# A change to a kernel

A Trainium2 kernel in raw Bass. Each change is traced through the code before it is run; then its result is given, and at the end why.

## The inputs

From the reference program:

~~~python
kernel_name = 'mk_gps_d1_gnn_r8_a1f707'
~~~

The reference program's inputs, by name, type and shape:

~~~text
x: float32 [1250, 512]
src: int32 [40000]
dst: int32 [40000]
edge_attr_20: float32 [40000, 20]
edge_attr_3: float32 [40000, 3]
edge_weight: float32 [40000]
L0_gnn_W_in2f_s: float32 [128, 128]
L0_gnn_W_in2f_v: float32 [128, 128]
L0_gnn_Wf1: float32 [20, 128]
L0_gnn_bf1: float32 [128]
L0_gnn_Wf2: float32 [128, 768]
L0_gnn_bf2: float32 [768]
L0_gnn_W1_s: float32 [256, 128]
L0_gnn_W1_v: float32 [256, 128]
L0_gnn_W2_s: float32 [128, 128]
L0_gnn_W2_v: float32 [128, 128]
L0_mix_Wq: float32 [512, 512]
L0_mix_bq: float32 [512]
L0_mix_Wk: float32 [512, 512]
L0_mix_bk: float32 [512]
L0_mix_Wv: float32 [512, 512]
L0_mix_bv: float32 [512]
L0_mix_Wo: float32 [512, 512]
L0_mix_bo: float32 [512]
L0_mix_gamma: float32 [512]
L0_mix_beta: float32 [512]
L0_ffn_router_w: float32 [8, 512]
L0_ffn_w_gate: float32 [8, 512, 1024]
L0_ffn_w_up: float32 [8, 512, 1024]
L0_ffn_w_down: float32 [8, 1024, 512]
~~~

## The kernel

This version passes the check below. Parts that the changes do not touch are left out, as marked.

~~~python
from contextlib import ExitStack
import concourse.bass as bass
from concourse import mybir
import numpy as np
F32 = mybir.dt.float32
BF16 = mybir.dt.bfloat16
I32 = mybir.dt.int32
U32 = mybir.dt.uint32
ALU = mybir.AluOpType
ACT = mybir.ActivationFunctionType
AX = mybir.AxisListType
P = 128
N, D = 1250, 512
NC_, CR = 10, 125
DJ = D // P
E = 40000
EP, EC = 125, 320
assert EP * EC == E
EF = E // P
# ... lines 20 to 28 left out
NG = -(-N // P)
TS = P // W
NB = NG * TS
assert N <= W * NB
DIV_S = 16
DIV_M = -(-2 ** DIV_S // NB)
assert N * DIV_M < 2 ** 24 and all((n * DIV_M) >> DIV_S == n // NB for n in range(N))
# ... lines 36 to 41 left out
SCOLS = -(-SMAX // P)
# ... lines 43 to 49 left out
GR = 16
GT = P // GR
ZG = -(-(NB + 1) * GT // P)
ZR = NB * GR // P
ZI = ZG + ZR
H = 8
# ... lines 56 to 62 stand in the diff
EPS = 1e-5
COLS = [(0, 500), (500, 500), (1000, 250)]
BIG = 3.0e38
C_ID, C_TRI, C_IOTA = 0, P, 2 * P
C_REV = C_IOTA + NB
C_ONE = C_REV + EX
# ... lines 69 to 79 left out
NCONST = C_DUMP + NBLK + 1
def constants():
# ... lines 82 to 85 left out
    c[:, C_REV:C_REV + EX] = EX - np.arange(EX)
# ... lines 87 to 89 left out
    c[:, C_DUMP:] = N + np.arange(P * (NBLK + 1)).reshape(P, NBLK + 1) % P
# ... lines 91 to 107 left out
class Chain:
    def __init__(self, eng, sem):
        self.eng, self.sem, self.n = eng, sem, 0
    def __call__(self, ins):
        self.n += 1
        ins.then_inc(self.sem, 1)
        self.eng.wait_ge(self.sem, self.n)
def gps_layer(nc, t, out):
    ctx = ExitStack()
    with ctx:
        def sb(name, shape, dt=F32):
            return ctx.enter_context(nc.sbuf_tensor(name, shape, dt))
        def sem(name):
            return ctx.enter_context(nc.semaphore(name))
        table = nc.dram_tensor("node_table", (N, D), F32, kind="Internal").ap()
        edge_list = nc.dram_tensor("edge_list", ((NT + ZG * GR + ZR) * P, RECW), F32, kind="Internal").ap()
        z_rows = nc.dram_tensor("z_rows", (N + P, D), F32, kind="Internal").ap()
        slot_list = nc.dram_tensor("slot_list", ((NBLK + 1) * BLK, 2), F32, kind="Internal").ap()
        acc = nc.dram_tensor("out_sums", (N + P, D), F32, kind="Internal").ap()
        psum = ctx.enter_context(nc.psum_tensor("psum", [P, 8 * 512], F32))
        bank = [psum[:, i * 512:(i + 1) * 512] for i in range(8)]
        const = sb("const", [P, NKEEP])
        ident = const[:, C_ID:C_ID + P]
        xrow = sb("xrow", [P, NC_, D])
        stats = sb("stats", [P, NC_, 6])
        mv = sb("mv", [P, NC_, 2])
        rstd = sb("rstd", [P, NC_])
        small = sb("small", [P, 4])
        st_group = sb("st_group", [1, SCOLS * P], I32)
        scratch = sb("scratch", [P, TS * SCOLS * P])
        st_tile = scratch[0:1, :].bitcast(I32).rearrange("p (j s) -> p j s", j=TS)
        passes = sb("passes", [1, 1], I32)
        perm = sb("perm", [1, NB], I32)
        pair = sb("pair", [P, 2, NC_, 2])
# ... lines 142 to 148 stand in the diff
        w1 = sb("w1", [P, 4, P])
        w2 = sb("w2", [P, 2, P])
        routw = sb("routw", [P, DJ, EX])
        passed, front_over = sem("passed"), sem("front_over")
        BY_ACT = 3
        at_a, at_v = {}, {}
        def wait_alone(eng, s, value):
            eng.wait_ge(s, value)
            eng.sem_inc(passed, 1)
# ... lines 158 to 165 left out
        with ExitStack() as inner:
            def sbi(name, shape, dt=F32):
                return inner.enter_context(nc.sbuf_tensor(name, shape, dt))
            to_i = sbi("to_i", [P, EK], I32)
            sconst = sbi("sconst", [P, NCONST - NKEEP])
            at_i = sbi("at_i", [P, EK], I32)
            at_f = sbi("at_f", [P, EK])
            bk = sbi("bk", [P, EK], BF16)
            from_i = sbi("from_i", [P, EK], I32)
# ... lines 175 to 180 left out
            place = sbi("place", [P, EK], I32)
            tri_b, sel_b, col_b = sbi("tri_b", [P, P], BF16), sbi("sel_b", [P, NB], BF16), sbi("col_b", [P, P + NB - 1], BF16)
            cnt_i, nt, off, end = sbi("edges_i", [P, 1], I32), sbi("nt", [P, 1]), sbi("off", [P, 1]), sbi("end", [P, 1])
# ... lines 184 to 186 left out
            tail_i, rest_i, zero_at = sbi("tail_i", [P, ZI], I32), sbi("rest_i", [P, ZI], I32), sbi("zero_at", [P, ZI], I32)
# ... lines 188 to 191 left out
            ns, ends, first = sbi("ns", [P, NG]), sbi("ends", [P, NG]), sbi("first", [P, NG])
# ... lines 193 to 198 left out
            dump = sbi("dump", [P, NBLK + 1, 2])
# ... lines 200 to 207 left out
            ks = sbi("ks", [P, 2, D])
            xT = sbi("xT", [P, DJ, N])
            xn = sbi("xn", [P, NC_, D])
            wq, wk, wv, wo = (sbi(n, [P, DJ, D]) for n in ("wq", "wk", "wv", "wo"))
            rows = sbi("rows", [P, 5, D])
# ... lines 213 to 216 left out
            qT = spare[:, 0:DJ * N].rearrange("p (m n) -> p m n", m=DJ)
            ke = spare[:, DJ * N:DJ * N + 2 * D].rearrange("p (a d) -> p a d", a=2)
            kt_ = sbi("kt_", [P, 2, D])
# ... lines 220 to 237 left out
            var_ready, root_done, mean_s, pe_s = (sem(n_) for n_ in ("var_ready", "norm_root", "norm_done", "turned"))
# ... lines 239 to 271 left out
            def offsets(eng, g):
                if g == 0:
                    eng.wait_ge(tabs_done, 1)
                return {(g, j): eng.value_load(perm[0:1, g * TS + j:g * TS + j + 1], min_val=0, max_val=NB - 1) for j in range(TS)}
            assert PROJ_END <= NQ
            if True:
                @block.sync
                def _(sp):
                    flat = lambda n: t[n].rearrange("p t -> (p t)")
                    main = lambda n: flat(n)[0:P * EF].rearrange("(p t) -> p t", t=EF)
                    last = lambda n: flat(n)[P * EF:E].rearrange("(p t) -> p t", t=1)
# ... lines 283 to 285 left out
                    sp.dma_start(to_i[:ELAST, EF:EK], last("src")).then_inc(load_s, 16)
# ... lines 287 to 301 left out
                    sp.dma_start(from_i[:ELAST, EF:EK], last("dst")).then_inc(load_e, 16)
# ... lines 303 to 307 left out
                    for u in range(NQ):
# ... lines 309 to 313 left out
                        if u == KEYS_IN:
# ... lines 315 to 317 left out
                            for i, n in enumerate(("bk", "bv", "bo", "gamma", "beta")):
                                sp.dma_start(rows[:, i, :], t[n].to_broadcast([P, D])).then_inc(load_m, 16)
                        if u == ZEROS_OUT:
                            sp.wait_ge(quad_mm, u)
                            sp.dma_start(z_rows[N:N + P, :], zeros[:, 0:D]).then_inc(zeros_out, 16)
                            sp.dma_start(acc[N:N + P, :], zeros[:, 0:D]).then_inc(zeros_out, 16)
                            sp.wait_ge(dump_made, 1)
                            sp.dma_start(slot_list.rearrange("(p b) o -> p (b o)", p=P), dump[:].rearrange("p b o -> p (b o)")).then_inc(zeros_out, 16)
                        if u == QUERIES_IN:
# ... lines 327 to 330 left out
                            sp.dma_start(bias[:], t["bf2"].to_broadcast([P, D])).then_inc(load_w, 16)
# ... lines 332 to 375 left out
                def _(pe):
# ... lines 377 to 438 left out
                    def kv_sums(c):
                        pe.wait_ge(v_rows, c + 1)
                        pe.wait_ge(ks_rows, c + 1)
                        for g in range(DJ):
                            ins = nc.tensor.matmul(bank[4 + g // 2][:, (g % 2) * 256:(g % 2) * 256 + P + 1], ks[:CR, c % 2, g * P:(g + 1) * P],
                                                   vs[:CR, c % 2, g, 0:P + 1], start=(c == 0 and g % 2 == 0), stop=(c == NC_ - 1),
                                                   skip_group_check=True)
# ... lines 446 to 541 left out
                def _(act):
# ... lines 543 to 547 left out
                    def copy_edges(g):
# ... lines 549 to 555 left out
                        nc.scalar.copy(fT[:, g % 2, 0:n_, :], TQ[:, 0:n_ * P].rearrange("p (i e) -> p i e", e=P)).then_inc(f_done, 1)
# ... lines 557 to 574 left out
                    def copy_table(c):
# ... lines 576 to 578 left out
                        nc.scalar.mul(tab[:CR, c % 2, :], bank[2][:CR, :], float(P) ** -0.5).then_inc(table_copied, 1)
# ... lines 580 to 597 left out
                    def copy_o(c):
# ... lines 599 to 603 left out
                        nc.scalar.copy(aoT[:, c % 2, :, :], bank[2][:, 0:DJ * CR].rearrange("p (j n) -> p j n", j=DJ)).then_inc(o_turned, 1)
# ... lines 605 to 613 left out
                    nc.scalar.copy(sel_b[:], sconst[:, C_SEL - NKEEP:C_SEL - NKEEP + NB]).then_inc(cast_s, 1)
# ... lines 615 to 642 left out
                def _(dve):
# ... lines 644 to 653 left out
                    def weights_b(g):
# ... lines 655 to 661 left out
                        nc.vector.tensor_tensor(cc[:, g % 2, 0:n_, 1:4], r[:, :, RY:RY + 3], rc[:, 0:n_].unsqueeze(2).to_broadcast([P, n_, 3]),
                                                ALU.mult).then_inc(cc_done, 1)
                    def equal(u):
# ... lines 665 to 668 left out
                        nc.vector.tensor_tensor(eq[:, u % 2, 0:n_], iota.to_broadcast([P, n_, W]),
                                                at_f[:, u * QC:u * QC + n_].unsqueeze(2).to_broadcast([P, n_, W]), ALU.is_equal).then_inc(eq_done, 1)
                    def record(u):
# ... lines 672 to 679 left out
                        nc.vector.tensor_tensor(r[:, :, RO:RDST].rearrange("p j (v w) -> p j v w", v=4),
                                                eq[:, u % 2, 0:n_].unsqueeze(2).to_broadcast([P, n_, 4, W]),
                                                cc[:, u // FG % 2, u % FG * QC:u % FG * QC + n_, :].unsqueeze(3).to_broadcast([P, n_, 4, W]), ALU.mult).then_inc(hot_done, 1)
# ... lines 683 to 692 left out
                    def ranks():
                        h_ = P // 2
# ... lines 695 to 704 left out
                    def tables():
# ... lines 706 to 734 left out
                        nc.vector.tensor_tensor(tb[:, 0:TS, :].rearrange("p j s -> p s j"), t_lo[:], t_hi[:], ALU.mult).then_inc(tabs_s, 1)
# ... lines 736 to 813 left out
                    for b in range(NB):
                        nc.vector.tensor_scalar(member[:, b, :], bk[:], float(b), None, ALU.is_equal).then_inc(member_s, 1)
# ... lines 816 to 823 left out
                    nc.vector.tensor_copy(nt[:], cnt_i[:]).then_inc(counted, 1)
# ... lines 825 to 855 left out
                    nc.vector.tensor_copy(dump[:, :, 0].bitcast(I32), sconst[:, C_DUMP - NKEEP:C_DUMP - NKEEP + NBLK + 1]).then_inc(dump_made, 1)
                    dve.wait_ge(load_e, 16 * 2)
                    for u in range(NQ + 1):
# ... lines 859 to 884 left out
                        if u in NORM_AT:
                            dve.wait_ge(root_done, 1)
                            for c in NORM_AT[u]:
                                nc.vector.tensor_scalar(xn[:CR, c, :], xrow[:CR, c, :], mv[:CR, c, 0:1], rstd[:CR, c:c + 1],
                                                        ALU.subtract, ALU.mult).then_inc(mean_s, 1)
# ... lines 890 to 893 left out
                        if u == TABS_AT:
# ... lines 895 to 897 left out
                            nc.vector.tensor_scalar(st_group[:], TAB[TS][0:1, 0:SCOLS * P], float(NG - 1), None, ALU.min).then_inc(tabs_done, 1)
# ... lines 899 to 920 left out
                    dve.sem_inc(front_over, 1)
        w_ctx = ctx.enter_context(ExitStack())
        halves = [w_ctx.enter_context(nc.sbuf_tensor(n_, [P, max(3 * DJ * HID, NG * 8 * P)], F32)) for n_ in ("shared0", "shared")]
        shared0, shared = halves
        wgate, wup, wdown = ([h_[:, i_ * DJ * HID:(i_ + 1) * DJ * HID].rearrange("p (j h) -> p j h", j=nj) for h_ in halves]
                             for i_, nj in enumerate((DJ, DJ, HM)))
        w_in_s = [sem(f"expert_loaded{u}") for u in range(2)]
# ... lines 928 to 930 left out
        with ExitStack() as agg_ctx:
            agg = shared[:, 0:NG * 8 * P].rearrange("p (g c) -> p g c", g=NG)
            with ExitStack() as edge_ctx:
# ... lines 934 to 950 left out
                if True:
                    @block.sync
                    def _(sp):
# ... lines 954 to 962 left out
                        def fetch(u, tiles):
                            for j in range(TS):
                                sp.dma_start(er[:, u, j, :], edge_list[bass.ds(tiles[j] * P, P), :]).then_inc(rec_in[u], 16)
# ... lines 966 to 976 left out
                    def _(pool):
                        n = n_passes(pool)
                        def gather(k):
                            ix = er[:, k // TS, k % TS, RDST:RDST + 1].bitcast(U32)
                            nc.gpsimd.indirect_dma_start(out=gat[:, k % G, :], out_offset=None, in_=table,
                                                         in_offset=bass.IndirectOffsetOnAxis(ap=ix, axis=0)).then_inc(gathered[k % G], 16)
# ... lines 983 to 994 left out
                    def _(act):
                        n = n_passes(act)
                        def copy_hidden(u, st):
                            act.wait_ge(turned_h, st + 1)
                            act.wait_ge(w_mm, st * TS + TS)
                            nc.scalar.copy(hT[:, u % 2, :], TP[u % 2][:]).then_inc(h_done, 1)
                        def seed(k, q):
                            if not (isinstance(q, int) and q < TS):
                                act.wait_ge(made, q * 2 - 2 * (TS - 1))
                            nc.scalar.copy(WP[k % TS][:], bias[:]).then_inc(seeded, 1)
                        def store_sums(st):
# ... lines 1006 to 1008 left out
                            nc.scalar.copy(agg[:, bass.ds(b, 1), :].rearrange("p b c -> p (b c)"), SUMS).then_inc(sums_read, 1)
                        act.sem_inc(sums_read, 1)
# ... lines 1011 to 1026 left out
                    def _(dve):
                        n = n_passes(dve)
                        def messages(k, q, st, landed):
# ... lines 1030 to 1033 left out
                            nc.vector.tensor_tensor(m[:, 0:8:7, :], g[:, 0:P].unsqueeze(1).to_broadcast([P, 2, P]),
                                                    w[:, 0:2 * P].rearrange("p (a f) -> p a f", a=2), ALU.mult).then_inc(made, 1)
                            nc.vector.tensor_tensor(m[:, 1:7, :].rearrange("p (a i) f -> p a i f", a=2),
                                                    g[:, P:D].rearrange("p (i f) -> p i f", i=3).unsqueeze(1).to_broadcast([P, 2, 3, P]),
                                                    w[:, 2 * P:4 * P].rearrange("p (a f) -> p a f", a=2).unsqueeze(2).to_broadcast([P, 2, 3, P]),
                                                    ALU.mult).then_inc(made, 1)
# ... lines 1040 to 1048 left out
                    def _(pe):
                        n = n_passes(pe)
                        def turn_hidden(u, st, landed):
                            pe.wait_ge(rec_in[u], landed)
                            for j in range(TS):
                                ins = nc.tensor.transpose(TP[u % 2][:, j * P:(j + 1) * P], er[:, u, j, 0:P], ident)
                            ins.then_inc(turned_h, 1)
                        def filters(k):
                            nc.tensor.matmul(WP[k % TS][:], hT[:, (k // TS) % 2, (k % TS) * P:(k % TS + 1) * P], wf2[:],
                                             start=False, stop=True, skip_group_check=True).then_inc(w_mm, 1)
                        def sums(u, st):
                            pe.wait_ge(made, st * (2 * TS) + 2 * TS)
                            pe.wait_ge(sums_read, st + 1)
                            for j in range(TS):
                                nc.tensor.matmul(SUMS[j * W:(j + 1) * W, 0:4 * P], er[:, u, j, RO:RO + W],
                                                 msg[:, (u % 2) * TS + j, 0:4, :].rearrange("p c f -> p (c f)"),
                                                 start=False, stop=True, skip_group_check=True)
                            for v in range(1, 4):
                                for j in range(TS):
                                    ins = nc.tensor.matmul(SUMS[j * W:(j + 1) * W, 4 * P:8 * P].rearrange("w (c f) -> w c f", f=P)[:, 0:v + 1:v, :],
                                                           er[:, u, j, RO + v * W:RO + (v + 1) * W],
                                                           msg[:, (u % 2) * TS + j, 3 + v:8:4 - v, :],
                                                           start=False, stop=(v == 3), skip_group_check=True)
                            ins.then_inc(summed, 1)
                        pe.sem_inc(w_mm, 2 * TS)
                        pe.sem_inc(summed, 2)
                        pe.wait_ge(front_over, 1)
                        for k in range(TS):
                            nc.tensor.matmul(WP[k][:], ident, wf2[:], start=True, stop=True)
                        pe.wait_ge(msg_clear, 1)
                        for k in range(2):
                            ins = nc.tensor.matmul(SUMS[:, k * 4 * P:(k + 1) * 4 * P], ident, msg[:, 0, 0:4, :].rearrange("p c f -> p (c f)"),
                                                   start=True, stop=True)
                        ins.then_inc(opened, 1)
                        for st in range(2):
                            turn_hidden(st, st, 16 * TS)
# ... lines 1085 to 1088 left out
                        with pe.Fori(0, n) as it:
                            for u in range(NU):
# ... lines 1091 to 1097 left out
                                turn_hidden((u + 2) % NU, st + 2, it * (16 * TS) + 16 * TS * (1 + (u + 2) // NU))
# ... lines 1099 to 1103 left out
            with nc.Block() as block:
                def place_sums(copy, at, i, g, half_, done):
                    src = bank[i % 4 * 2 + half_][:].rearrange("p (c j w) -> p c w j", c=4, j=TS)
                    for j in range(TS):
                        ins = copy(aggT[:].rearrange("p c (w b) -> p c w b", b=NB)[:, half_ * 4:half_ * 4 + 4, :, bass.ds(at[g, j], 1)], src[:, :, :, j:j + 1])
                    ins.then_inc(done, 1)
                @block.sync
                def _(sp):
# ... lines 1112 to 1116 left out
                    for w, view, nj in w_views:
                        sp.dma_start(w[0], view[:, 0:nj, :]).then_inc(w_in_s[0], 16)
                @block.vector
                def _(dve):
                    a, b = float(2 * P) ** -0.5, float(P) ** -0.5
                    def part(g):
                        nc.vector.tensor_tensor(agg[:, g, :], agg[:, g, :], agg[:, g - 1, :], ALU.subtract).then_inc(parted, 1)
# ... lines 1124 to 1131 left out
                    nc.vector.tensor_scalar(w1[:, 0, :], w1[:, 0, :], Y0 * a, None, ALU.mult)
                    nc.vector.tensor_scalar(w1[:, 1, :], w1[:, 1, :], a / float(np.sqrt(3.0)), None, ALU.mult)
                    nc.vector.tensor_scalar(w1[:, 2, :], w1[:, 2, :], a, None, ALU.mult)
                    nc.vector.tensor_scalar(w1[:, 3, :], w1[:, 3, :], Y0 * a, None, ALU.mult)
                    nc.vector.tensor_scalar(w2[:], w2[:], b, None, ALU.mult).then_inc(w_scaled, 1)
                @block.tensor
                def _(pe):
                    for i, g in enumerate(reversed(range(NG))):
# ... lines 1140 to 1143 left out
                        for c in range(8):
                            ins = nc.tensor.transpose(psum[:, (i % 4) * 1024 + c * P:(i % 4) * 1024 + (c + 1) * P], agg[:, g, c * P:(c + 1) * P], ident)
                        ins.then_inc(agg_turned, 1)
                @block.scalar
                def _(act):
                    for i, g in enumerate(reversed(range(NG))):
                        act.wait_ge(agg_turned, i + 1)
                        place_sums(nc.scalar.copy, at_a, i, g, 0, placed_a)
                        if g < BY_ACT:
                            place_sums(nc.scalar.copy, at_a, i, g, 1, placed_c)
            with ExitStack() as node_ctx:
                def sbn(name, shape, dt=F32):
                    return node_ctx.enter_context(nc.sbuf_tensor(name, shape, dt))
                sT = sbn("sT", [P, N])
                vT = sbn("vT", [P, 3, N])
                z = sbn("z", [P, ZB, D])
# ... lines 1160 to 1174 stand in the diff
                    "node_mm", "node_copied", "node_soft", "node_s_done", "node_s_steps"))
                g_mm, x2_done, z_done, z_turn, z_turned, l_mm = (sem(n_) for n_ in ("gnn_mm", "x2_done", "z_done", "z_turn", "z_turned", "logits_mm"))
                z_out, nchain, d_done, e_done, m_done, p_mm2 = (sem(n_) for n_ in (
                    "z_out", "node_chain", "gap_done", "gap_exp", "choices", "prefix_mm"))
                z_out = [z_out] + [sem(f"z_out{i}") for i in range(1, ZB)]
# ... lines 1180 to 1184 left out
                with nc.Block() as block:
                    @block.sync
                    def _(sp):
                        sp.dma_start(tok[:CR, :], t["token_cols"]).then_inc(tok_in, 16)
                        for w, view, nj in w_views:
                            sp.dma_start(w[1], view[:, nj:2 * nj, :]).then_inc(w_in_s[1], 16)
# ... lines 1191 to 1199 left out
                    def _(pe):
# ... lines 1201 to 1221 left out
                        def turn(c):
                            pe.wait_ge(z_done, c + 1)
                            if c >= 2:
                                pe.wait_ge(z_turned, c - 1)
                            for j in range(DJ):
                                ins = nc.tensor.transpose(bank[4 + c % 2][:, j * CR:(j + 1) * CR], z[:CR, c % ZB, j * P:(j + 1) * P],
                                                          const[:CR, C_ID:C_ID + CR])
                            ins.then_inc(z_turn, 1)
                        def logits(c):
                            pe.wait_ge(z_turned, c + 1)
                            for j in range(DJ):
                                ins = nc.tensor.matmul(bank[6][:CR, c * EX:(c + 1) * EX], zc[:, c % 2 * DJ + j, :], routw[:, j, :],
# ... lines 1234 to 1239 left out
                        for c in range(NC_ + 2):
                            if c + 2 < NC_:
                                second_layer(c + 2)
                            if 1 <= c <= NC_:
                                turn(c - 1)
# ... lines 1245 to 1249 left out
                        by_e = mtot[:CR].rearrange("p c e -> p e c")
                        nc.tensor.matmul(bank[5][:, 0:NC_ * EX], const[:CR, C_ONE:C_ONE + P], by_e, start=True, stop=True).then_inc(p_mm2, 1)
                        nc.tensor.matmul(bank[7][:CR, 0:NC_ * EX], const[:CR, C_TRI:C_TRI + CR], by_e, start=True, stop=True).then_inc(p_mm2, 1)
                    @block.scalar
                    def _(act):
                        nc.scalar.preload_act_table_set("natural_log_exp_and_others")
                        def layer(k):
                            n0, nn = COLS[k]
                            for o in range(OUTS):
# ... lines 1259 to 1261 left out
                                if o:
                                    nc.scalar.copy(vT[:, o - 1, n0:n0 + nn], ps).then_inc(n_copied, 1)
# ... lines 1264 to 1273 left out
                        def copy_turned(c):
                            act.wait_ge(z_turn, c + 1)
                            if c >= 2:
                                act.wait_ge(l_mm, c - 1)
                            nc.scalar.copy(zc[:, c % 2 * DJ:(c % 2 + 1) * DJ, :], bank[4 + c % 2][:, 0:DJ * CR].rearrange("p (j n) -> p j n", j=DJ)).then_inc(z_turned, 1)
# ... lines 1279 to 1286 left out
                        for c in range(NC_):
                            if c + 1 < NC_:
                                root(c + 1)
                            if c >= 1:
                                copy_turned(c - 1)
                            if c == AT:
                                layer(2)
                        copy_turned(NC_ - 1)
                        act.wait_ge(d_done, 1)
                        nc.scalar.activation(dd[:CR, :], dd[:CR, :], ACT.Exp).then_inc(e_done, 1)
                    @block.vector
                    def _(dve):
                        link = Chain(dve, nchain)
# ... lines 1300 to 1305 stand in the diff
                        nc.vector.tensor_copy(tok_b[:CR], tok_2[:CR])
                        for k in range(2):
                            nc.vector.tensor_copy(pair[:CR, k, :, 0].bitcast(I32), tok[:CR, :])
                        def soft(k):
                            n0, nn = COLS[k]
                            dve.wait_ge(s_soft, k + 1)
                            nc.vector.scalar_tensor_tensor(sT[:, n0:n0 + nn], s_r[:, 0:nn], LOG2, s_l[:, 0:nn],
                                                           ALU.subtract, ALU.add).then_inc(s_done, 1)
                        def residual(c):
                            dve.wait_ge(g_mm, c + 1)
                            ps = bank[2 + c % 2][:CR, :]
                            xs, xv = xrow[:CR, c, 0:P], xrow[:CR, c, P:D].rearrange("p (d i) -> p i d", i=3)
                            nc.vector.tensor_tensor(xs, xs, ps[:, 0:P], ALU.add)
                            nc.vector.tensor_tensor(xv, xv, ps[:, P:D].rearrange("p (i d) -> p i d", i=3), ALU.add).then_inc(x2_done, 1)
# ... lines 1320 to 1323 left out
                        def normalise(c):
# ... lines 1325 to 1328 left out
                            nc.vector.tensor_scalar(z[:CR, c % ZB, :], xrow[:CR, c, :], mv[:CR, c, 0:1], rstd[:CR, c:c + 1],
                                                    ALU.subtract, ALU.mult).then_inc(z_done, 1)
# ... lines 1331 to 1341 left out
                        R_ = [CR, NC_, EX]
                        rev = const[:CR, C_REV:C_REV + EX].unsqueeze(1).to_broadcast(R_)
                        def first_max(lg_, m, k):
                            link(nc.vector.tensor_reduce(m[:CR, :], lg_, AX.X, ALU.max))
                            link(nc.vector.tensor_tensor(t1[:CR], lg_, m[:CR, :].unsqueeze(2).to_broadcast(R_), ALU.is_equal))
                            link(nc.vector.tensor_tensor(t2[:CR], t1[:CR], rev, ALU.mult))
                            link(nc.vector.tensor_reduce(mx[:CR, :], t2[:CR], AX.X, ALU.max))
                            link(nc.vector.tensor_tensor(oh[:CR, k], t2[:CR], mx[:CR, :].unsqueeze(2).to_broadcast(R_), ALU.is_equal))
                        lg = bank[6][:CR, 0:NC_ * EX].rearrange("p (c e) -> p c e", c=NC_)
                        first_max(lg, m1, 0)
                        link(nc.vector.scalar_tensor_tensor(lg2[:CR], oh[:CR, 0], -BIG, lg, ALU.mult, ALU.add))
                        first_max(lg2[:CR], m2, 1)
                        nc.vector.tensor_tensor(mtot[:CR], oh[:CR, 0], oh[:CR, 1], ALU.add).then_inc(m_done, 1)
                        nc.vector.tensor_tensor(dd[:CR], m2[:CR], m1[:CR], ALU.subtract).then_inc(d_done, 1)
# ... lines 1356 to 1371 stand in the diff
                        dve.wait_ge(e_done, 1)
                        link(nc.vector.tensor_scalar(mx[:CR], dd[:CR], 1.0, None, ALU.add))
                        link(nc.vector.reciprocal(pair[:CR, 0, :, 1], mx[:CR]))
                        link(nc.vector.tensor_tensor(pair[:CR, 1, :, 1], dd[:CR], pair[:CR, 0, :, 1], ALU.mult))
        with ExitStack() as inner:
            def sbi(name, shape, dt=F32):
                return inner.enter_context(nc.sbuf_tensor(name, shape, dt))
            ids = sbi("ids", [P, 2])
            to = sbi("to", [P, 2])
            first_ids = sbi("first_ids", [P, 2], I32)
            near = sbi("near", [P, 2, NC_])
            rank_in = sbi("rank_in", [P, 2, NC_])
            pick = sbi("pick", [P, 2, NC_, P], BF16)
# ... lines 1385 to 1412 stand in the diff
                @block.gpsimd
                def _(pool):
                    nb = n_blocks(pool)
                    pool.sem_inc(turned, 1)
                    def enter(n0, n1):
                        for n_ in range(n0, n1):
                            k, c = n_ // NC_, n_ % NC_
                            nc.gpsimd.indirect_dma_start(
                                out=slot_list, out_offset=bass.IndirectOffsetOnAxis(ap=slots[:CR, k, c:c + 1].bitcast(U32), axis=0),
                                in_=pair[:CR, k, c, :], in_offset=None).then_inc(y_out, 16)
                    def gather(ix):
                        nc.gpsimd.indirect_dma_start(out=zb[:], out_offset=None, in_=z_rows,
                                                     in_offset=bass.IndirectOffsetOnAxis(ap=ix.bitcast(U32), axis=0)).then_inc(z_in, 16)
                    def give(waited):
                        wait_alone(pool, gated, waited)
                        nc.gpsimd.indirect_dma_start(out=acc, out_offset=bass.IndirectOffsetOnAxis(ap=to[:, 0:1].bitcast(U32), axis=0),
                                                     in_=yo[:], in_offset=None, compute_op=ALU.add).then_inc(y_out, 16)
# ... lines 1430 to 1434 left out
                    pool.wait_ge(turned, 2)
                    gather(first_ids[:, 1:2])
                    enter(6, 2 * NC_)
                    pool.wait_ge(y_out, LISTED)
                    with pool.Fori(2, nb + 1) as b:
                        wait_alone(pool, turned, b + 1)
                        pool.dma_start(ids[:], slot_list[bass.ds(b * BLK, BLK), :]).then_inc(ids_in, 16)
                        wait_alone(pool, y_out, b * 16 + (LISTED - 32))
                        pool.dma_start(to[:], slot_list[bass.ds(b * BLK - 2 * BLK, BLK), :]).then_inc(to_in, 16)
                        wait_alone(pool, ids_in, b * 16 - 16)
# ... lines 1445 to 1447 left out
                    wait_alone(pool, y_out, nb * 16 + (LISTED - 16))
                    pool.dma_start(to[:], slot_list[bass.ds(nb * BLK - BLK, BLK), :]).then_inc(to_in, 16)
# ... lines 1450 to 1452 left out
                def _(pe):
                    def first_tokens(n_):
                        for c in range(NC_):
                            if c % (NC_ // 2) == 0:
                                pe.wait_ge(picked_s, 2 * n_ + 1 + c // (NC_ // 2))
                            for k in range(2):
                                ins = nc.tensor.matmul(bank[5 + n_][:, 0:1], pick[:CR, n_, c, :], tok_b[:CR, c, k:k + 1],
                                                       start=(c == 0 and k == 0), stop=(c == NC_ - 1 and k == 1))
# ... lines 1461 to 1491 stand in the diff
                    nc.scalar.activation(rstd[:CR, :], rstd[:CR, :], ACT.Silu)
# ... lines 1493 to 1501 stand in the diff
                    wait_alone(act, y_out, nb * 16 + LISTED)
                    flat = lambda a: a.rearrange("n d -> (n d)").rearrange("(a b) -> a b", a=80)
                    act.dma_start(flat(out), flat(acc[0:N, :])).then_inc(stored, 16)
                    act.wait_ge(stored, 16)
# ... lines 1506 to 1512 stand in the diff
                    def turn(landed):
                        dve.wait_ge(z_in, landed)
                        for i in range(BLK // W):
                            for q in range(P // W):
                                ins = nc.vector.transpose(zN[q * W:(q + 1) * W, :, i * W:(i + 1) * W],
                                                          zb[i * W:(i + 1) * W, :].rearrange("t (j p) -> t j p", j=DJ)[:, :, q * W:(q + 1) * W])
                        ins.then_inc(turned, 1)
                    def picks(n_):
                        for h_ in range(2):
                            c0, c1 = h_ * NC_ // 2, (h_ + 1) * NC_ // 2
                            R_ = [CR, c1 - c0, P]
                            nc.vector.tensor_tensor(pick[:CR, n_, c0:c1, :], const[:CR, C_RANK:C_RANK + P].unsqueeze(1).to_broadcast(R_),
                                                    rank_in[:CR, n_, c0:c1].unsqueeze(2).to_broadcast(R_), ALU.is_equal).then_inc(picked_s, 1)
                    def in_block(n_):
                        link(nc.vector.scalar_tensor_tensor(near[:CR], slot_f[:CR], float(BLK), slot_f[:CR], ALU.is_le, ALU.mult))
# ... lines 1528 to 1532 left out
                    link(nc.vector.tensor_scalar(slot_f[:CR], slot_f[:CR], -float(BLK), 0.0, ALU.add, ALU.max))
# ... lines 1534 to 1537 left out
                        nc.vector.tensor_copy(first_ids[:, n_:n_ + 1], bank[5 + n_][:, 0:1]).then_inc(ids_found, 1)
                    turn(16)
                    copy_turned(2)
                    def gate(b):
                        dve.wait_ge(y_bank, b + 2)
                        dve.wait_ge(y_out, b * 16 + LISTED)
# ... lines 1544 to 1559 stand in the diff
                    gate(nb - 1)
def _by_component(w):
    return np.ascontiguousarray(np.stack([w[:P]] + [w[P + i::3] for i in range(3)], axis=1))
def kernel(**inputs):
    import concourse.bacc as bacc
    from concourse.bass_utils import run_bass_kernel_spmd
# ... lines 1566 to 1569 left out
    four = lambda w: np.ascontiguousarray(np.stack([w[:, 0, :, 0], w[:, 1, :, 0], w[:, 1, :, 1], w[:, 0, :, 1]], axis=1).reshape(w.shape[0], D))
    host = {
        "consts": constants(), "x": a["x"], "records": records.reshape(EP, EC, REC),
        "src": a["src"].reshape(EP, EC), "dst": a["dst"].reshape(EP, EC),
        "token_cols": np.ascontiguousarray(np.arange(N, dtype=np.int32).reshape(NC_, CR).T),
# ... lines 1575 to 1577 left out
        "routw": np.ascontiguousarray(a["L0_ffn_router_w"].T.reshape(DJ, P, EX).transpose(1, 0, 2)),
        "wq": _by_component(a["L0_mix_Wq"]), "wk": _by_component(a["L0_mix_Wk"]), "wv": _by_component(a["L0_mix_Wv"]),
        "wo": np.ascontiguousarray(a["L0_mix_Wo"].reshape(DJ, P, D).transpose(1, 0, 2)),
        "bq": np.ascontiguousarray(a["L0_mix_bq"].reshape(DJ, P).T),
    }
    for n in ("bk", "bv", "bo", "gamma", "beta"):
        host[n] = a["L0_mix_" + n].reshape(1, D)
# ... lines 1585 to 1593 left out
    out = nc.dram_tensor("out_x", (N, D), F32, kind="ExternalOutput").ap()
# ... lines 1595 to 1597 left out
~~~

## The check

Each version is built for the chip and then run in the instruction-level simulator with its race detector on. The run must end, and the outputs must be finite and agree with the reference within bounds. A version can fail by a data race, a semaphore race, a deadlock, NaN or inf, wrong values, a read of memory that it has not written, or a refusal by the build. The simulator fills memory that was never written with NaN and refuses most reads of bytes that still belong to an earlier tile.

## Change 1, to the kernel above

~~~diff
--- before.py
+++ after.py
@@ -56,7 +56,8 @@
 EX, HID = 8, 1024
 HM = HID // P
 BLK = 128
-NBLK = 2 * N // BLK + EX
+HALF = BLK // 2
+NBLK = 2 * N // BLK + 3 * EX + 2
 LOG2 = float(np.log(2.0))
 Y0 = float(1.0 / np.sqrt(4.0 * np.pi))
 Y1 = float(np.sqrt(3.0 / (4.0 * np.pi)))
@@ -142,7 +143,7 @@
         slot_f = sb("slot_f", [P, 2, NC_])
         slots = sb("slots", [P, 2, NC_], I32)
         tok_b = sb("tok_b", [P, NC_, 2], BF16)
-        starts = sb("starts", [1, EX + 1], I32)
+        starts = sb("starts", [1, 2 * EX + 1], I32)
         bias = sb("bias", [P, D])
         wf2 = sb("wf2", [P, D])
         w_in = sb("w_in", [P, 2, P])
@@ -1160,15 +1161,18 @@
                 zc = sbn("zc", [P, 2 * DJ, CR])
                 s_r, s_l = scratch[:, 0:500], scratch[:, 500:1000]
                 RT = [P, NC_, EX]
-                lg2, t1, t2, mtot, pos = (scratch[:, 1000 + i * NC_ * EX:1000 + (i + 1) * NC_ * EX].rearrange("p (c e) -> p c e", c=NC_)
-                                          for i in range(5))
+                lg2, t1, t2, mtot, pos, pos_2 = (scratch[:, 1000 + i * NC_ * EX:1000 + (i + 1) * NC_ * EX].rearrange("p (c e) -> p c e", c=NC_)
+                                          for i in range(6))
                 oh, prod = sbn("oh", [P, 2, NC_, EX]), sbn("prod", [P, 2, NC_, EX])
                 m1, m2, mx, dd = (sbn(n_, [P, NC_]) for n_ in ("m1", "m2", "mx", "dd"))
                 zero80 = sbn("zero80", [P, NC_ * EX])
                 before = sbn("before", [P, NC_ * EX + 1])
                 cnt_i = sbn("cnt_i", [P, EX], I32)
                 cnt_f, off_e = sbn("cnt_f", [P, EX]), sbn("off_e", [P, EX])
-                start_f = sbn("start_f", [P, EX + 1])
+                start_f = sbn("start_f", [P, 2 * EX + 1])
+                share = sbn("share", [P, EX + 1])
+                runs = sbn("runs", [P, EX, 2])
+                low, high = sbn("low", [P, EX]), sbn("high", [P, EX])
                 tok = sbn("tok", [P, NC_], I32)
                 tok_2 = sbn("tok_2", [P, NC_, 2], I32)
                 n_mm, n_copied, s_soft, s_done, s_step = (sem(n_) for n_ in (
@@ -1300,6 +1304,7 @@
                         nc.vector.memset(zero80[:], 0.0)
                         nc.vector.memset(before[:, 0:1], 0.0)
                         nc.vector.memset(start_f[:, 0:1], 0.0)
+                        nc.vector.memset(share[:, 0:1], 0.0)
                         dve.wait_ge(tok_in, 16)
                         nc.vector.tensor_scalar(tok_2[:CR, :, 0], tok[:CR, :], 0xFFE0, None, ALU.bitwise_and)
                         link(nc.vector.tensor_scalar(tok_2[:CR, :, 1], tok[:CR, :], 0x1F, None, ALU.bitwise_and))
@@ -1356,16 +1361,34 @@
                         dve.wait_ge(p_mm2, 1)
                         link(nc.vector.tensor_tensor_scan(before[:, 1:], bank[5][:, 0:NC_ * EX], zero80[:], 0.0, ALU.add, ALU.max))
                         link(nc.vector.tensor_tensor(cnt_f[:], before[:, NC_:NC_ * EX + 1:NC_], before[:, 0:NC_ * EX:NC_], ALU.subtract))
-                        link(nc.vector.tensor_scalar(cnt_i[:], cnt_f[:], 1.0, float(BLK - 1), ALU.max, ALU.add))
-                        link(nc.vector.tensor_scalar(cnt_i[:], cnt_i[:], BLK.bit_length() - 1, None, ALU.arith_shift_right))
+                        link(nc.vector.tensor_scalar(cnt_i[:], cnt_f[:], 1.0, float(HALF - 1), ALU.max, ALU.add))
+                        link(nc.vector.tensor_scalar(cnt_i[:], cnt_i[:], HALF.bit_length() - 1, None, ALU.arith_shift_right))
                         link(nc.vector.tensor_copy(cnt_f[:], cnt_i[:]))
-                        link(nc.vector.tensor_tensor_scan(start_f[:, 1:], cnt_f[:], zero80[:, 0:EX], 0.0, ALU.add, ALU.max))
-                        link(nc.vector.scalar_tensor_tensor(off_e[:], start_f[:, 0:EX], float(BLK), before[:, 0:NC_ * EX:NC_], ALU.mult, ALU.subtract))
+                        link(nc.vector.tensor_tensor_scan(low[:], cnt_f[:], zero80[:, 0:EX], 0.0, ALU.add, ALU.max))
+                        link(nc.vector.tensor_copy(cnt_i[:], low[:]))
+                        link(nc.vector.tensor_scalar(cnt_i[:], cnt_i[:], 1, None, ALU.bitwise_and))
+                        nc.vector.tensor_scalar(share[:, EX:], cnt_i[:, EX - 1:], -1.0, None, ALU.mult)
+                        nc.vector.tensor_scalar(runs[:, :, 1], cnt_i[:], -1.0, 2.0, ALU.mult, ALU.add)
+                        link(nc.vector.tensor_scalar(share[:, 1:EX], cnt_i[:, 0:EX - 1], -1.0, 2.0, ALU.mult, ALU.add))
+                        link(nc.vector.tensor_tensor(cnt_f[:], cnt_f[:], share[:, 0:EX], ALU.subtract))
+                        link(nc.vector.tensor_tensor(cnt_f[:], cnt_f[:], share[:, 1:], ALU.subtract))
+                        link(nc.vector.tensor_scalar(runs[:, :, 0], cnt_f[:], 0.5, 1.0, ALU.mult, ALU.max))
+                        link(nc.vector.tensor_tensor_scan(start_f[:, 1:], runs[:].rearrange("p e k -> p (e k)"), zero80[:, 0:2 * EX], 0.0, ALU.add, ALU.max))
                         nc.vector.tensor_copy(starts[:], start_f[0:1, :])
+                        nc.vector.tensor_scalar(low[:], share[:, 0:EX], 1.0, None, ALU.subtract)
+                        link(nc.vector.scalar_tensor_tensor(high[:], runs[:, :, 0], 2.0, share[:, 0:EX], ALU.mult, ALU.add))
+                        nc.vector.tensor_scalar(high[:], high[:], 1.0, None, ALU.add)
+                        nc.vector.scalar_tensor_tensor(off_e[:], share[:, 0:EX], -0.5, start_f[:, 0:2 * EX:2], ALU.mult, ALU.add)
                         dve.wait_ge(p_mm2, 2)
                         by_c = lambda a: a.rearrange("p (e c) -> p c e", c=NC_)
                         link(nc.vector.tensor_tensor(pos[:CR], by_c(bank[7][:CR, 0:NC_ * EX]), by_c(before[:CR, 0:NC_ * EX]), ALU.add))
-                        link(nc.vector.tensor_tensor(pos[:CR], pos[:CR], off_e[:CR, :].unsqueeze(1).to_broadcast(R_), ALU.add))
+                        each = lambda a: a.unsqueeze(1).to_broadcast(R_)
+                        link(nc.vector.tensor_tensor(pos[:CR], pos[:CR], each(before[:CR, 0:NC_ * EX:NC_]), ALU.subtract))
+                        nc.vector.scalar_tensor_tensor(pos_2[:CR], each(off_e[:CR, :]), float(BLK), pos[:CR], ALU.mult, ALU.add)
+                        nc.vector.scalar_tensor_tensor(t1[:CR], pos[:CR], 1.0 / HALF, each(low[:CR, :]), ALU.mult, ALU.is_lt)
+                        link(nc.vector.scalar_tensor_tensor(t2[:CR], pos[:CR], 1.0 / HALF, each(high[:CR, :]), ALU.mult, ALU.is_ge))
+                        link(nc.vector.tensor_tensor(t2[:CR], t2[:CR], t1[:CR], ALU.subtract))
+                        link(nc.vector.scalar_tensor_tensor(pos[:CR], t2[:CR], float(HALF), pos_2[:CR], ALU.mult, ALU.add))
                         link(nc.vector.tensor_tensor(prod[:CR], oh[:CR], pos[:CR].unsqueeze(1).to_broadcast([CR, 2, NC_, EX]), ALU.mult))
                         link(nc.vector.tensor_reduce(slot_f[:CR], prod[:CR], AX.X, ALU.add))
                         nc.vector.tensor_copy(slots[:CR], slot_f[:CR])
@@ -1385,28 +1408,29 @@
             zb = sbi("zb", [P, D])
             zT = sbi("zT", [P, DJ, BLK])
             zN = sbi("zN", [P, DJ, BLK])
-            sg = sbi("sg", [P, 4, BLK])
-            hid = sbi("hid", [P, HM, BLK])
+            sg = sbi("sg", [P, 2, D])
+            hid = sbi("hid", [P, 2, D])
+            hidT = sbi("hidT", [P, HM, BLK])
             yo = sbi("yo", [P, D])
             yraw = sbi("yraw", [P, D])
-            ids_in, z_in, turned, zt_done, gu_mm, silu_done, hid_slots, y_mm, y_bank, y_out = (sem(n_) for n_ in (
-                "ids_loaded", "tokens_gathered", "tokens_turned", "tokens_copied", "gate_up_mm", "silu_done", "hidden_slots",
+            ids_in, z_in, turned, zt_done, gu_mm, silu_done, hid_done, hid_turned, hid_copied, y_mm, y_bank, y_out = (sem(n_) for n_ in (
+                "ids_loaded", "tokens_gathered", "tokens_turned", "tokens_copied", "gate_up_mm", "silu_done", "hidden_done", "hidden_turned_b", "hidden_copied_b",
                 "down_mm", "down_bank", "down_added"))
             LISTED = 16 * 2 * NC_
-            GATE_AT, TURN_M = 5, 3
             gated = sem("gated")
             picked_s, ids_mm, ids_found, to_in, stored = (sem(n_) for n_ in (
                 "first_tokens_picked", "first_tokens_mm", "first_tokens_found", "targets_loaded", "stored"))
             echain = sem("expert_chain")
             with nc.Block() as block:
-                GU = bank[1:3]
+                GATE, UP, Y, TURNED = (bank[0], bank[2]), (bank[1], bank[3]), bank[4], (bank[7], bank[5])
+                LAST_RUN = 2 * EX - 1
                 def n_blocks(eng):
-                    return eng.value_load(starts[0:1, EX:EX + 1], min_val=EX, max_val=NBLK)
+                    return eng.value_load(starts[0:1, LAST_RUN:LAST_RUN + 1], min_val=LAST_RUN, max_val=NBLK)
                 @block.sync
                 def _(sp):
                     with sp.Fori(0, EX // 2 - 1) as e2:
                         for u in range(2):
-                            end = sp.value_load(starts[0:1, bass.ds(e2 * 2 + (u + 1), 1)], min_val=1, max_val=NBLK)
+                            end = sp.value_load(starts[0:1, bass.ds(e2 * 4 + (2 * u + 2), 1)], min_val=1, max_val=NBLK)
                             wait_alone(sp, y_mm, end)
                             for w, view, nj in w_views:
                                 sp.dma_start(w[u][:, :, :], view[:, bass.ds((e2 * 2 + (u + 2)) * nj, nj), :]).then_inc(w_in_s[u], 16)
@@ -1461,31 +1485,57 @@
                         ins.then_inc(ids_mm, 1)
                     first_tokens(0)
                     first_tokens(1)
-                    with pe.Fori(0, EX // 2) as e2:
+                    def run_blocks(at, after, parts):
+                        first = pe.value_load(starts[0:1, at], min_val=0, max_val=NBLK)
+                        end = pe.value_load(starts[0:1, after], min_val=1, max_val=NBLK)
+                        with pe.Fori(first, end) as b:
+                            def hidden(dest, w, h_):
+                                for j in range(DJ):
+                                    for lo, hi, u in parts:
+                                        ins = nc.tensor.matmul(dest[lo:hi, :], zT[:, j, lo:hi], w[u][:, j, h_ * D:(h_ + 1) * D],
+                                                               start=(j == 0), stop=(j == DJ - 1), skip_group_check=True)
+                                ins.then_inc(gu_mm, 1)
+                            def turn_hidden(h_):
+                                pe.wait_ge(hid_done, b * 2 + (h_ + 1))
+                                for q in range(DJ):
+                                    ins = nc.tensor.transpose(TURNED[h_][:, q * BLK:(q + 1) * BLK], hid[:, h_, q * P:(q + 1) * P], ident)
+                                ins.then_inc(hid_turned, 1)
+                            def down(m):
+                                for lo, hi, u in parts:
+                                    ins = nc.tensor.matmul(Y[lo:hi, :], hidT[:, m, lo:hi], wdown[u][:, m, :],
+                                                           start=(m == 0), stop=(m == HM - 1), skip_group_check=True)
+                                if m == HM - 1:
+                                    ins.then_inc(y_mm, 1)
+                            pe.wait_ge(zt_done, b + 1)
+                            hidden(GATE[0], wgate, 0)
+                            hidden(UP[0], wup, 0)
+                            hidden(GATE[1], wgate, 1)
+                            turn_hidden(0)
+                            hidden(UP[1], wup, 1)
+                            pe.wait_ge(hid_copied, b * 2 + 1)
+                            pe.wait_ge(y_bank, b + 1)
+                            for m in range(HM // 2 - 1):
+                                down(m)
+                            turn_hidden(1)
+                            down(HM // 2 - 1)
+                            pe.wait_ge(hid_copied, b * 2 + 2)
+                            for m in range(HM // 2, HM):
+                                down(m)
+                    def alone(u):
+                        return [(0, BLK, u)]
+                    def beside(u):
+                        return [(0, HALF, u), (HALF, BLK, 1 - u)]
+                    pe.wait_ge(w_in_s[0], 48)
+                    with pe.Fori(0, EX // 2 - 1) as e2:
                         for u in range(2):
-                            first = pe.value_load(starts[0:1, bass.ds(e2 * 2 + u, 1)], min_val=0, max_val=NBLK)
-                            end = pe.value_load(starts[0:1, bass.ds(e2 * 2 + (u + 1), 1)], min_val=1, max_val=NBLK)
-                            wait_alone(pe, w_in_s[u], e2 * 48 + 48)
-                            with pe.Fori(first, end) as b:
-                                pe.wait_ge(zt_done, b + 1)
-                                def down(m):
-                                    pe.wait_ge(hid_slots, b * HM + (m + 3))
-                                    if m == 0:
-                                        pe.wait_ge(y_bank, b + 1)
-                                    ins = nc.tensor.matmul(bank[4][:], hid[:, m, :], wdown[u][:, m, :], start=(m == 0), stop=(m == HM - 1))
-                                    if m == HM - 1:
-                                        ins.then_inc(y_mm, 1)
-                                for m in range(HM):
-                                    pe.wait_ge(hid_slots, b * HM + (m + 1))
-                                    for w, o in ((wgate, 0), (wup, BLK)):
-                                        for j in range(DJ):
-                                            ins = nc.tensor.matmul(GU[m % 2][:, o:o + BLK], w[u][:, j, m * P:(m + 1) * P], zT[:, j, :],
-                                                                   start=(j == 0), stop=(j == DJ - 1))
-                                    ins.then_inc(gu_mm, 1)
-                                    if m >= 2:
-                                        down(m - 2)
-                                for m in (HM - 2, HM - 1):
-                                    down(m)
+                            run_blocks(bass.ds(e2 * 4 + 2 * u, 1), bass.ds(e2 * 4 + (2 * u + 1), 1), alone(u))
+                            wait_alone(pe, w_in_s[1 - u], e2 * 48 + 48 * (u + 1))
+                            run_blocks(bass.ds(e2 * 4 + (2 * u + 1), 1), bass.ds(e2 * 4 + (2 * u + 2), 1), beside(u))
+                    k = LAST_RUN - 3
+                    run_blocks(slice(k, k + 1), slice(k + 1, k + 2), alone(0))
+                    pe.wait_ge(w_in_s[1], 48 * EX // 2)
+                    run_blocks(slice(k + 1, k + 2), slice(k + 2, k + 3), beside(0))
+                    run_blocks(slice(k + 2, k + 3), slice(k + 3, k + 4), alone(1))
                 @block.scalar
                 def _(act):
                     nb = n_blocks(act)
@@ -1493,9 +1543,11 @@
                     act.sem_inc(y_bank, 1)
                     act.sem_inc(gated, 1)
                     with act.Fori(0, nb) as b:
-                        for m in range(HM):
-                            act.wait_ge(gu_mm, b * HM + (m + 1))
-                            nc.scalar.activation(sg[:, m % 4, :], GU[m % 2][:, 0:BLK], ACT.Silu).then_inc(silu_done, 1)
+                        for h_ in range(2):
+                            act.wait_ge(gu_mm, b * 4 + (2 * h_ + 1))
+                            nc.scalar.activation(sg[:, h_, :], GATE[h_][:], ACT.Silu).then_inc(silu_done, 1)
+                            act.wait_ge(hid_turned, b * 2 + (h_ + 1))
+                            nc.scalar.copy(hidT[:, h_ * DJ:(h_ + 1) * DJ, :], TURNED[h_][:].rearrange("p (q n) -> p q n", q=DJ)).then_inc(hid_copied, 1)
                         act.wait_ge(y_mm, b + 1)
                         act.wait_ge(gated, b + 1)
                         nc.scalar.copy(yraw[:], bank[4][:]).then_inc(y_bank, 1)
@@ -1506,7 +1558,6 @@
                 @block.vector
                 def _(dve):
                     nb = n_blocks(dve)
-                    dve.sem_inc(hid_slots, 2)
                     def copy_turned(blocks):
                         dve.wait_ge(turned, blocks)
                         nc.vector.tensor_copy(zT[:], zN[:]).then_inc(zt_done, 1)
@@ -1544,16 +1595,15 @@
                         dve.wait_ge(to_in, b * 16 + 16)
                         nc.vector.tensor_scalar(yo[:], yraw[:], to[:, 1:2], None, ALU.mult).then_inc(gated, 1)
                     def block_(b, last):
-                        for m in range(HM):
-                            if m == HM - 1:
-                                dve.wait_ge(gu_mm, b * HM + HM)
-                                copy_turned(b + 3)
-                            if m == TURN_M:
-                                turn(b * 16 + 32)
-                            if m == GATE_AT and last is not None:
-                                gate(last)
-                            dve.wait_ge(silu_done, b * HM + (m + 1))
-                            nc.vector.tensor_tensor(hid[:, m, :], sg[:, m % 4, :], GU[m % 2][:, BLK:2 * BLK], ALU.mult).then_inc(hid_slots, 1)
+                        if last is not None:
+                            gate(last)
+                        dve.wait_ge(zt_done, b + 1)
+                        turn(b * 16 + 32)
+                        for h_ in range(2):
+                            dve.wait_ge(silu_done, b * 2 + (h_ + 1))
+                            dve.wait_ge(gu_mm, b * 4 + (2 * h_ + 2))
+                            nc.vector.tensor_tensor(hid[:, h_, :], sg[:, h_, :], UP[h_][:], ALU.mult).then_inc(hid_done, 1)
+                        copy_turned(b + 3)
                     block_(0, None)
                     with dve.Fori(1, nb) as b:
                         block_(b, b - 1)
~~~

### Trace

1. The hunks in order.
   - NBLK goes from 27 to 45; HALF=64 is added.
   - `starts` and `start_f` grow to 17 columns.
   - `pos_2` is a sixth 80-column slice of `scratch`; `share`, `runs`, `low` and `high` are new SBUF tensors.
   - `share[:, 0:1]` gets a memset.
   - The slot arithmetic is rewritten in half blocks.
   - `sg` and `hid` become [P,2,D]; `hidT` is new. `hid_slots` gives way to `hid_done`, `hid_turned` and `hid_copied`.
   - Banks: GATE 0/2, UP 1/3, Y 4, TURNED 7/5. `n_blocks` reads index 15, and sync waits on `starts[4*e2+2u+2]`.
   - PE runs `alone` and `beside` blocks. ACT does silu plus the turned copy. DVE `block_` is reordered.

2. Space. `pos_2` ends at column 1480. The passing code needs 1400 columns, and `scratch` holds TS*SCOLS*128. The 32x32 DVE transposes stepping by W suggest W=32, so TS=4 and the width is a multiple of 512, hence at least 1536: it fits. The expert phase grows by 6 KiB beside two 48 KiB weight halves and a 20 KiB `xrow`, far from 208 KiB. The semaphore count and hidden tensor names cannot be formed from the printed lines.

3. Does the half-block layout map tokens one to one? h_e = (max(cnt,1)+63)>>6 and `low` is its running sum. `share[e]` is 1 after an odd sum and 2 after an even one; share[0]=0 and share[8] is -parity. So h - share[e] - share[e+1] is always even, and half of it, at least 1, is the alone run.
   Take h=3,5: sums 3 and 8. share[1]=1, so expert 0 has (3-0-1)/2=1 alone block and one beside block. share[2]=2, so expert 1 has (5-1-2)/2=1 alone block and two beside blocks. Starts are 0,1,2,3,5.

4. Slots. The slot is 128*start - 64*share + pos, plus 64 at or above `high`, minus 64 below `low`. Expert 1 has start 2 and share 1: its first half lands at 192, the upper half of block 1. Its alone halves land at 256 and 320. Half 3 lands at 384, the lower half of block 3. Half 4 meets high=2*1+1+1=4 and lands at 512, the lower half of block 4.
   Expert 2 has start 5 and share 2, low=1. Its half 0 is at 640-128-64=448, the upper half of block 3; its half 1 is at 576, the upper half of block 4. No slot collides. Quotients by 64 are exact in fp32 at the thresholds.

5. Bounds. Blocks total about H/2 plus two per clamped expert; H is at most 47, so roughly 40 against NBLK=45. The minimum is 8 alone plus 7 beside, which is 15, equal to `min_val=LAST_RUN`. `slot_list`, `dump` and C_DUMP scale with NBLK+1. An unused slot keeps its dump row, unique modulo 128 within a block.

6. Are unlinked DVE results read too early? The Trainium skill's vector page warns that DRAIN does not make a same-engine read-after-write safe. `share[:, EX:]` and `runs[:, :, 1]` are followed by the linked `share[:, 1:EX]` before any reader; a wait on the later DVE instruction covers the earlier ones, the queue being strict FIFO. `low`, the second `high` write and `off_e` come before two linked `pos` operations; their readers follow. `high` in place reads a linked write. `pos_2` and `t1` precede the linked `t2`. The memset of `share` precedes a linked tok operation. `zero80[:, 0:16]` was memset. Closed.

7. Operands. `cnt_i[:, EX - 1:]` and `share[:, EX:]` are both [P,1]. `runs` flattens to 16 columns against `start_f[:, 1:]` of 16. Broadcasts through `each` are [CR,NC_,EX]. `is_lt` and `is_ge` stand as second operations on fp32 SBUF tensors. All have matching shapes.

8. PE weights. For e2=0: alone(0) runs starts 0..1, waits `w_in_s[1]` at 48, then beside(0); alone(1) runs 2..3, waits `w_in_s[0]` at 96, then beside(1) runs 3..4. At e2=2 the final such wait is `w_in_s[0]` at 192, matching four loads of 48. The tail has k=12: alone(0), wait `w_in_s[1]` at 192, beside(0), alone(1) up to index 15. Sync reloads buffer u only after `y_mm` reaches starts[2e+2], the end of the shared run that last uses expert e. No premature overwrite and no cycle.

9. Do the two halves in one bank destroy each other's accumulation? Rows 0-63 and 64-127 each issue `start=(j == 0)`. The Trainium skill's PSUM page gives the zero region as the bank times the written 32-partition quadrants. The parts own quadrants 0-1 and 2-3, so neither clears the other. Output partitions start at 0 and 64, legal column tiles.

10. First block. `gu_mm` goes GATE0=1, UP0=2, GATE1=3, UP1=4. ACT waits on 1 and 3, DVE on 2 and 4. `turn_hidden(0)` waits `hid_done` 1, reachable because GATE1 was issued before it. ACT copies TURNED[0], then runs silu 1; DVE multiplies; `turn_hidden(1)` follows. Down 0..3 has `hid_copied` 1, and down 4..7 has 2. The order of m=h_*4+q agrees with `hidT` and `wdown`.

11. Reuse in block b+1. GATE/UP are rewritten after PE waited `hid_done` 2b+2, which implies silu finished. TURNED follows `hid_copied` 2b+2. `hid` rewrites follow `gu_mm` 4b+6, issued after the old transposes; `sg` and `hidT` are covered through PE order likewise. Y waits `y_bank` b+2. Bank 5 also held `first_tokens(0)`, but DVE's `first_ids` copy precedes its first `hid_done`. Each bank changes hands under a wait.

12. DVE ordering. `copy_turned(b+3)` overwrites `zT` after `gu_mm` 4b+4, so all PE reads of it are complete. `dve.wait_ge(zt_done, b + 1)` now orders the `zN` rewrite behind that copy, replacing the distance the removed m loop gave.

13. Can the earlier `gate(last)` deadlock? gate(b-1) needs `y_bank` b+1, which ACT supplies at the end of block b-1, having `gated` b from gate(b-2). Its target load occurs in Pool iteration b+1, needing `turned` b+2, reached by the turn in block b-1, and earlier gives whose gates are done. Then turn(b*16+32) needs that iteration's gather, whichever side of `give` the hidden lines place it. At b=nb-1 the gather at iteration nb exists; gate(nb-1) follows Pool's final target load. Progress is kept.

14. The riskiest access is the split accumulation in shared PSUM banks, closed by quadrant-sized zero regions, with weight reuse closed by `starts[2e+2]`. What stays open is only hidden names and counts. The forecast is that the version runs to the end with correct values.

Verdict before the run: it passes the check (chance of passing: 83 in 100).

### Result

The version passed the check.

## Why change 1 passed

A near version failed with a data race:

~~~text
RaceCondition: Single-core race (core 0)
WRITE(zN) without proper synchronization with prior op READ(zN) which is DVE instruction #1774, but this WRITE is only synchronized with DVE instructions through #1773.
Prior Instruction I-10182 : DVE TensorCopy wait:S[tokens_turned]>=2 out=[dt.float32@zT_set:[[512, 128], [1, 512]]] in=[dt.float32@zN_set:[[512, 128], [1, 512]]]  update:S[tokens_copied]++1
Current Instruction I-10184 : DVE StreamTranspose wait:S[tokens_gathered]>=32 out=[dt.float32@zN_set:[[512, 32], [128, 4], [1, 32]]] in=[dt.float32@zb_set:[[512, 32], [128, 4], [1, 32]]] 
~~~

From that version to this one:

~~~diff
--- before.py
+++ after.py
@@ -1598,4 +1598,5 @@
                         if last is not None:
                             gate(last)
+                        dve.wait_ge(zt_done, b + 1)
                         turn(b * 16 + 32)
                         for h_ in range(2):
~~~

The easiest place to break was the reuse of `zN` inside `block_`. `copy_turned` reads it with `nc.vector.tensor_copy(zT[:], zN[:])`, which increments `zt_done`, and the next `turn(b * 16 + 32)` overwrites it with the 32x32 transposes on the same engine. In the new order the last act of one block is `copy_turned(b + 3)`, and the next block's `turn` can follow it with only `gate` between. In block 0, `turn` follows the `copy_turned(2)` before the loop with nothing between.

The line `dve.wait_ge(zt_done, b + 1)` closes this: block b's input copy is the (b+1)th increment, so the copy has finished reading before the first transpose writes.

The near version lacks exactly that line. Its message names the pair: the TensorCopy of `zN` waiting `tokens_turned` at 2, and the StreamTranspose waiting `tokens_gathered` at 32, which is `turn` at b=0. The write was ordered only through DVE instruction #1773, and the read is #1774.

The rule is from the message: program order on DVE does not count as order for a write after a read. The vector page states a measured hazard for read-after-write only; whether this overwrite would harm a chip was not run.

In the old loop `copy_turned(b + 3)` came at `m == HM - 1` and `turn` at `m == TURN_M` of the next block, behind `silu_done` waits that depended on the copied `zT`.

The trace in hindsight. Step 12 decided it: it names the `zN` rewrite and quotes the wait that the near version lacks. Its phrase "the distance the removed m loop gave" is false: the old protection was the wait on `silu_done`, which needs gate matmuls that waited on `zt_done`, not distance. Step 6 says unlinked results are covered because "a wait on the later DVE instruction covers the earlier ones"; the pass supports that for these lines in the checker. Step 2's "W=32" was an inference from left-out lines, as were the semaphore count and tensor names; the clean build settles those doubts. Step 10 gives a wrong reason: `hid_done` 1 needs `silu_done` 1 and `gu_mm` 2, so it is reachable because GATE0 and UP0 were issued before `turn_hidden(0)`; GATE1 plays no part in it. Step 13 left the gather's place to hidden lines; the run ended. Step 5's "roughly 40" is an estimate, below 45.

To carry over. When a loop is reordered so that a copy out of a buffer ends one trip and the next trip's first writes refill it on the same engine, look for a semaphore wait that covers the copy (here `zt_done`, on the copy itself) or an explicit drain, because the checker does not accept program order between them.
